# Rebalancing the interleave of feed-forward matmuls, attention chunks and norm work across TensorE, ScalarE, VectorE and GpSimd in a two-phase fused kernel

A Trainium2 kernel in raw Bass, reviewed for correctness before it was run.

## The reference

~~~python
import numpy as np
import jax
import jax.numpy as jnp
def _softmax(x, axis=-1):
    return jax.nn.softmax(x, axis=axis)
def _gelu(x):
    return jax.nn.gelu(x, approximate=True)
def _silu(x):
    return jax.nn.silu(x)
def _sigmoid(x):
    return jax.nn.sigmoid(x)
def _layernorm(x, axis=-1, eps=1e-05):
    m = jnp.mean(x, axis=axis, keepdims=True)
    v = jnp.var(x, axis=axis, keepdims=True)
    return (x - m) / jnp.sqrt(v + eps)
def _scatter_add(tgt, idx, src, axis=0):
    return tgt.at[idx].add(src)
def _segment_sum(src, seg, n):
    return jax.ops.segment_sum(src, seg, n)
kernel_name = 'mk_hybrid_d1_jaxref_r4_a2e620'
def setup_inputs(seed: int=0):
    np.random.seed(seed)
    _w = jnp.asarray
    def _L0_attn_a_setup():
        import jax, jax.numpy as jnp
        import numpy as np
        N_HEADS = 16
        EPS = 1e-06
        def _feature_map(x):
            return jax.nn.elu(x) + 1.0
        key = jax.random.key(seed)
        k1, k2, k3 = jax.random.split(key, 3)
        B, S, D = (1, 512, 256)
        x = jax.random.normal(k1, (B, S, D), dtype=jnp.float32)
        causal_mask = jnp.tril(jnp.ones((S, S), dtype=bool))[None, None]
        W_qkv = jax.random.normal(k2, (D, 3 * D), dtype=jnp.float32) / np.sqrt(D)
        W_out = jax.random.normal(k3, (D, D), dtype=jnp.float32) / np.sqrt(D)
        return {'x': x, 'causal_mask': causal_mask, 'W_qkv': W_qkv, 'W_out': W_out}
    _L0_attn_a_in = _L0_attn_a_setup()
    def _L0_attn_b_setup():
        import jax, jax.numpy as jnp
        import numpy as np
        import math
        B, S, DIM = (2, 512, 256)
        H, KVH = (16, 4)
        HD = DIM // H
        WINDOW = 64
        ROPE_BASE = 10000.0
        EPS = 1e-06
        def _rms_norm(v):
            return v * jax.lax.rsqrt(jnp.mean(v * v, axis=-1, keepdims=True) + EPS)
        def _rope_tables(seqlen, dtype):
            inv_freq = 1.0 / ROPE_BASE ** (jnp.arange(0, HD, 2, dtype=jnp.float32) / HD)
            t = jnp.arange(seqlen, dtype=jnp.float32)
            freqs = jnp.outer(t, inv_freq)
            return (jnp.cos(freqs).astype(dtype)[None, None], jnp.sin(freqs).astype(dtype)[None, None])
        def _apply_rotary(v, cos, sin):
            half = v.shape[-1] // 2
            v1, v2 = (v[..., :half], v[..., half:])
            return jnp.concatenate((v1 * cos + v2 * sin, -v1 * sin + v2 * cos), axis=-1)
        key = jax.random.key(seed)
        ks = jax.random.split(key, 6)
        s = 0.02
        return {'x': jax.random.normal(ks[0], (B, S, DIM), jnp.float32), 'Wq': jax.random.normal(ks[1], (DIM, DIM), jnp.float32) * s, 'Wk': jax.random.normal(ks[2], (KVH * HD, DIM), jnp.float32) * s, 'Wv': jax.random.normal(ks[3], (KVH * HD, DIM), jnp.float32) * s, 'Wo': jax.random.normal(ks[4], (DIM, DIM), jnp.float32) * s, 'q_gain': jnp.ones((H,), jnp.float32), 'pair_mix': jnp.tile(jnp.eye(2, dtype=jnp.float32), (H // 2, 1, 1)) + 0.01 * jax.random.normal(ks[5], (H // 2, 2, 2), jnp.float32)}
    _L0_attn_b_in = _L0_attn_b_setup()
    def _L0_ffn_setup():
        import jax, jax.numpy as jnp
        import numpy as np
        EPS = 1e-05
        def _quantize(W):
            gamma = jnp.mean(jnp.abs(W))
            return jnp.clip(jnp.round(W / (gamma + EPS)), -1.0, 1.0)
        key = jax.random.key(seed)
        k_x, k_w1, k_b1, k_w2, k_b2 = jax.random.split(key, 5)
        n_embd = 256
        d_ff = 4 * n_embd
        B, S = (4, 1024)
        bound1 = 1.0 / np.sqrt(n_embd)
        bound2 = 1.0 / np.sqrt(d_ff)
        x = jax.random.normal(k_x, (B, S, n_embd), dtype=jnp.float32)
        W1 = jax.random.uniform(k_w1, (d_ff, n_embd), jnp.float32, -bound1, bound1)
        b1 = jax.random.uniform(k_b1, (d_ff,), jnp.float32, -bound1, bound1)
        W2 = jax.random.uniform(k_w2, (n_embd, d_ff), jnp.float32, -bound2, bound2)
        b2 = jax.random.uniform(k_b2, (n_embd,), jnp.float32, -bound2, bound2)
        return {'x': x, 'W1': W1, 'b1': b1, 'W2': W2, 'b2': b2}
    _L0_ffn_in = _L0_ffn_setup()
    _d = {'L0_attn_a_x': _L0_attn_a_in['x'], 'L0_attn_a_causal_mask': _L0_attn_a_in['causal_mask'], 'L0_attn_a_W_qkv': _L0_attn_a_in['W_qkv'], 'L0_attn_a_W_out': _L0_attn_a_in['W_out'], 'L0_attn_b_Wq': _L0_attn_b_in['Wq'], 'L0_attn_b_Wk': _L0_attn_b_in['Wk'], 'L0_attn_b_Wv': _L0_attn_b_in['Wv'], 'L0_attn_b_Wo': _L0_attn_b_in['Wo'], 'L0_attn_b_q_gain': _L0_attn_b_in['q_gain'], 'L0_attn_b_pair_mix': _L0_attn_b_in['pair_mix'], 'L0_ffn_W1': _L0_ffn_in['W1'], 'L0_ffn_b1': _L0_ffn_in['b1'], 'L0_ffn_W2': _L0_ffn_in['W2'], 'L0_ffn_b2': _L0_ffn_in['b2']}
    _x0 = _d['L0_attn_a_x']
    _d['L0_attn_a_x'] = jax.random.normal(jax.random.fold_in(jax.random.key(seed), 1), (32, 512, 256), dtype=_x0.dtype)
    del _x0
    return _d
def reference(L0_attn_a_x, L0_attn_a_causal_mask, L0_attn_a_W_qkv, L0_attn_a_W_out, L0_attn_b_Wq, L0_attn_b_Wk, L0_attn_b_Wv, L0_attn_b_Wo, L0_attn_b_q_gain, L0_attn_b_pair_mix, L0_ffn_W1, L0_ffn_b1, L0_ffn_W2, L0_ffn_b2):
    def _L0_attn_a_ref(x, causal_mask, W_qkv, W_out):
        import jax, jax.numpy as jnp
        import numpy as np
        N_HEADS = 16
        EPS = 1e-06
        def _feature_map(x):
            return jax.nn.elu(x) + 1.0
        B, S, D = x.shape
        H = N_HEADS
        hd = D // H
        qkv = x @ W_qkv
        q, k, v = jnp.split(qkv, 3, axis=-1)
        def to_heads(t):
            return t.reshape(B, S, H, hd).transpose(0, 2, 1, 3)
        q, k, v = (to_heads(q), to_heads(k), to_heads(v))
        phi_q = _feature_map(q)
        phi_k = _feature_map(k)
        k_cum = jnp.cumsum(phi_k, axis=2)
        kv = jnp.einsum('bhsi,bhsj->bhsij', phi_k, v)
        kv_cum = jnp.cumsum(kv, axis=2)
        numer = jnp.einsum('bhsi,bhsij->bhsj', phi_q, kv_cum)
        denom = jnp.einsum('bhsi,bhsi->bhs', phi_q, k_cum) + EPS
        attn_out = numer / denom[..., None]
        attn_out = attn_out.transpose(0, 2, 1, 3).reshape(B, S, D)
        return attn_out @ W_out
    def _L0_attn_b_ref(x, Wq, Wk, Wv, Wo, q_gain, pair_mix):
        import jax, jax.numpy as jnp
        import numpy as np
        import math
        B, S, DIM = (2, 512, 256)
        H, KVH = (16, 4)
        HD = DIM // H
        WINDOW = 64
        ROPE_BASE = 10000.0
        EPS = 1e-06
        def _rms_norm(v):
            return v * jax.lax.rsqrt(jnp.mean(v * v, axis=-1, keepdims=True) + EPS)
        def _rope_tables(seqlen, dtype):
            inv_freq = 1.0 / ROPE_BASE ** (jnp.arange(0, HD, 2, dtype=jnp.float32) / HD)
            t = jnp.arange(seqlen, dtype=jnp.float32)
            freqs = jnp.outer(t, inv_freq)
            return (jnp.cos(freqs).astype(dtype)[None, None], jnp.sin(freqs).astype(dtype)[None, None])
        def _apply_rotary(v, cos, sin):
            half = v.shape[-1] // 2
            v1, v2 = (v[..., :half], v[..., half:])
            return jnp.concatenate((v1 * cos + v2 * sin, -v1 * sin + v2 * cos), axis=-1)
        bsz, seqlen, dim = x.shape
        q = (x @ Wq.T).reshape(bsz, seqlen, H, HD).transpose(0, 2, 1, 3)
        k = (x @ Wk.T).reshape(bsz, seqlen, KVH, HD).transpose(0, 2, 1, 3)
        v = (x @ Wv.T).reshape(bsz, seqlen, KVH, HD).transpose(0, 2, 1, 3)
        q = _rms_norm(q)
        k = _rms_norm(k)
        cos, sin = _rope_tables(seqlen, q.dtype)
        q = _apply_rotary(q, cos, sin)
        k = _apply_rotary(k, cos, sin)
        q = q * q_gain.astype(q.dtype)[None, :, None, None]
        rep = H // KVH
        k_full = jnp.repeat(k, rep, axis=1)
        v_full = jnp.repeat(v, rep, axis=1)
        pos = jnp.arange(seqlen)
        mask = (pos[:, None] >= pos[None, :]) & (pos[:, None] - pos[None, :] < WINDOW)
        scale = 1.0 / math.sqrt(HD)
        scores = jnp.einsum('bhqd,bhkd->bhqk', q, k_full) * scale
        scores = jnp.where(mask[None, None], scores, jnp.finfo(scores.dtype).min)
        att = jax.nn.softmax(scores, axis=-1)
        y = jnp.einsum('bhqk,bhkd->bhqd', att, v_full)
        yp = y.reshape(bsz, H // 2, 2, seqlen, HD)
        y = jnp.einsum('bpitd,poi->bpotd', yp, pair_mix.astype(y.dtype)).reshape(bsz, H, seqlen, HD)
        out = y.transpose(0, 2, 1, 3).reshape(bsz, seqlen, dim) @ Wo.T
        return out
    def _L0_ffn_ref(x, W1, b1, W2, b2):
        import jax, jax.numpy as jnp
        import numpy as np
        EPS = 1e-05
        def _quantize(W):
            gamma = jnp.mean(jnp.abs(W))
            return jnp.clip(jnp.round(W / (gamma + EPS)), -1.0, 1.0)
        Wq1 = _quantize(W1)
        Wq2 = _quantize(W2)
        h = jax.nn.relu(jnp.einsum('bsd,fd->bsf', x, Wq1) + b1)
        out = jnp.einsum('bsf,df->bsd', h, Wq2) + b2
        return out
    x = L0_attn_a_x
    x = x + _L0_attn_a_ref(_layernorm(x, axis=-1), L0_attn_a_causal_mask, L0_attn_a_W_qkv, L0_attn_a_W_out)
    x = x + _L0_ffn_ref(_layernorm(x, axis=-1), L0_ffn_W1, L0_ffn_b1, L0_ffn_W2, L0_ffn_b2)
    x = x + _L0_attn_b_ref(_layernorm(x, axis=-1), L0_attn_b_Wq, L0_attn_b_Wk, L0_attn_b_Wv, L0_attn_b_Wo, L0_attn_b_q_gain, L0_attn_b_pair_mix)
    x = x + _L0_ffn_ref(_layernorm(x, axis=-1), L0_ffn_W1, L0_ffn_b1, L0_ffn_W2, L0_ffn_b2)
    return x
_drawn_inputs = setup_inputs
def setup_inputs(seed=0):
    import zlib
    import numpy as np
    out = dict(_drawn_inputs(seed))
    spreads = {'L0_attn_b_q_gain': (1.0, 0.6)}
    factors = {'L0_attn_b_Wq': 8.0,
     'L0_attn_b_Wk': 8.0,
     'L0_attn_b_Wv': 8.0,
     'L0_attn_b_Wo': 8.0,
     'L0_attn_b_pair_mix': 8.0,
     'L0_ffn_b1': 8.0,
     'L0_ffn_b2': 8.0}
    for name, (base, spread) in spreads.items():
        noise = np.random.default_rng([zlib.crc32(name.encode()), seed]).standard_normal(out[name].shape)
        drawn = base * np.exp(spread * noise) if base else spread * noise
        out[name] = jnp.asarray(drawn.astype(out[name].dtype))
    for name, factor in factors.items():
        out[name] = (out[name] * factor).astype(out[name].dtype)
    return out
~~~

## The kernel before

This version passed the check below.

Parts that the change does not touch are left out, as marked.

~~~python
from contextlib import ExitStack
import numpy as np
import concourse.bass as bass
from concourse import mybir
ALU = mybir.AluOpType
ACT = mybir.ActivationFunctionType
X = mybir.AxisListType.X
F32 = mybir.dt.float32
F32R = mybir.dt.float32r
BF16 = mybir.dt.bfloat16
P = 128
NSEQ, S, D = 32, 512, 256
NT = S // P
KB = D // P
H, HD = 16, 16
HB = H // KB
HV = HD + 1
FF = 4 * D
FB = FF // P
KVH = 4
REP = H // KVH
W = 64
NBL = S // W
QK = (H + KVH) * HD
NB = QK + KVH * HD
SLOT = 4 * HD
LN_EPS, A_EPS, RMS_EPS, Q_EPS = 1e-5, 1e-6, 1e-6, 1e-5
MASKED = -1e30
ROOT_GUESS = 0x5F3759DF
SAFE_SCORE = 40.0
_WIDTHS = dict(ident=P, causal=P, heads=HB * HV, parity=2, kodd=W, keven=W, qodd=P, qeven=P,
# ... lines 32 to 36 left out
NCONST = _at
def constants():
# ... lines 39 to 52 left out
    put("qodd", np.where(np.tile(odd.T, (2, 1)), 0.0, MASKED))
    put("qeven", np.where(np.tile(even.T, (2, 1)), 0.0, MASKED))
# ... lines 55 to 63 left out
def build(nc, x, w_qkv, w_out, w_b, wo_b, gain, mix, w1, b1, w2, b2, const, out):
    with ExitStack() as ctx:
        def sb(name, shape, dt=F32):
            return ctx.enter_context(nc.sbuf_tensor(name, shape, dt))
        def sem(name):
            return ctx.enter_context(nc.semaphore(name))
        cst = sb("cst", [P, NCONST])
        C = {n: cst[:, a:b] for n, (a, b) in COL.items()}
# ... lines 72 to 150 left out
        Q = [ctx.enter_context(nc.psum_tensor(f"Q{n}", [P, S], F32)) for n in range(4)]
        HID = [ctx.enter_context(nc.psum_tensor(f"HID{n}", [P, S], F32)) for n in range(2)]
        Y = [ctx.enter_context(nc.psum_tensor(f"Y{n}", [P, S], F32)) for n in range(2)]
# ... lines 154 to 175 left out
        QKV_BANK = (2, 3, 0, 1)
        TURN_BANK = (2, 3, 0, 1)
# ... lines 178 to 180 left out
        N_LOADS = 11
        N_PREPARED = 24
# ... lines 183 to 249 left out
        def _(pe):
# ... lines 251 to 257 left out
                    for j, (a, b) in enumerate(((lh, rh), (lh, rl), (ll, rh))):
                        mm = pe.matmul(dst, a, b, start=(start and k == 0 and j == 0), stop=(last and k == n - 1 and j == 2))
                return mm
            def norm_transpose(n, turn, banks):
                for hf in range(2):
                    pe.wait_ge(n.normed, turn * NT + 2 * hf + 2)
                    for k in range(KB):
                        for t in range(2):
                            mm = pe.transpose(banks[hf][:, k * D + t * P:k * D + (t + 1) * P],
                                              n.xn[:, 2 * hf + t, k * P:(k + 1) * P], ident)
                    mm.then_inc(n.turned, 1)
            def f_norm(turn):
                if needed(turn * FB):
                    pe.wait_ge(f_act, turn * FB)
                norm_transpose(ff, turn, HID)
            def f_up(turn, fb):
                if fb == 0:
                    pe.wait_ge(ff.lo, turn * 2 + 2)
                if fb >= 2:
                    pe.wait_ge(f_act, turn * FB + fb - 1)
                for k in range(KB):
                    for j, src in enumerate((ff.xh, ff.xl)):
                        mm = pe.matmul(HID[fb % 2][:], w1t[:, k, fb * P:(fb + 1) * P], src[:, k, :],
                                       start=(k == 0 and j == 0), stop=(k == KB - 1 and j == 1))
                mm.then_inc(f_h, 1)
            def f_down(turn, fb):
                pe.wait_ge(f_lo, turn * FB + fb + 1)
                if fb == 0:
                    if needed(turn * 2):
                        pe.wait_ge(f_out, turn * 2)
                    for t in range(NT):
                        for j, b in enumerate((b2_h, b2_l)):
                            pe.matmul(Y[t // 2][:, (t % 2) * D:(t % 2 + 1) * D], ones_r[:], b[:],
                                      start=(t % 2 == 0 and j == 0), stop=False, skip_group_check=True)
                for t in range(NT):
                    for j, h in enumerate((f_hh, f_hl)):
                        mm = pe.matmul(Y[t // 2][:, (t % 2) * D:(t % 2 + 1) * D], h[:, fb % 2, t * P:(t + 1) * P],
                                       w2t[:, fb, :], start=False, stop=(fb == FB - 1 and j == 1), skip_group_check=True)
                mm.then_inc(f_w2, 1)
            def f_unit(turn, k):
                if turn is not None:
                    if k + 1 < FB:
                        f_up(turn, k + 1)
                    if k >= 0:
                        f_down(turn, k)
            def carried(turn, k):
                f_unit(turn, FB - 2 + k)
            def alone(own, carry, last):
                carried(carry, 0)
                carried(carry, 1)
                if own is not None:
                    f_norm(own)
                    for k in range(-1, FB if last else FB - 2):
                        f_unit(own, k)
# ... lines 312 to 323 left out
            def program(guarded):
                def phase1(s):
# ... lines 326 to 347 left out
                    def scores(ch, r):
                        if ch == 0 and r == 0:
                            pe.wait_ge(a_qz_s, (a + 1) * 4)
                            pe.wait_ge(a_ph, (a + 1) * 4)
                        if 4 * ch + r >= 2:
                            pe.wait_ge(a_sm, a * 16 + 4 * ch + r - 1)
                        rows = slice(32 * r, 32 * r + 32)
                        for k in range(KB):
                            mm = pe.matmul(Q[r % 2][:, k * 2 * P:(k + 1) * 2 * P].rearrange("p (e q) -> p e q", e=2),
                                           a_kT[rows, k, ch * P:(ch + 1) * P], a_qz[rows, k, :, ch * P:(ch + 1) * P],
                                           start=(k == 0), stop=(k == KB - 1), skip_group_check=True)
                        mm.then_inc(a_sc, 1)
                    def state(ch):
                        pe.wait_ge(a_v_s, a * NT + (NT if ch == 0 else ch + 1))
# ... lines 362 to 364 left out
                        for k in range(KB):
                            mm = pe.matmul(Q[3][:, k * HB * HV:(k + 1) * HB * HV].rearrange("p (h j) -> p h j", h=HB),
                                           a_kt[:, ch, k * P:(k + 1) * P], a_v[:, ch, k * HB:(k + 1) * HB, :],
                                           start=(ch == 0 and k == 0), stop=True, skip_group_check=True)
                        mm.then_inc(a_u, 1)
                    def numer(ch, r):
                        if r == 0:
# ... lines 372 to 388 left out
                        if r == 3:
                            mm.then_inc(a_o, 1)
                    def turn_y(ch):
                        pe.wait_ge(a_yn, a * NT + ch + 1)
                        for k in range(KB):
                            mm = pe.transpose(Q[2][:, k * P:(k + 1) * P], a_y[:, k * P:(k + 1) * P], ident)
                        mm.then_inc(a_t, 1)
                    def project(ch):
                        pe.wait_ge(a_l, a * NT + ch + 1)
                        three(Q[2][:, 0:D], lambda k: (a_yh[:, k, :], a_yl[:, k, :]),
# ... lines 399 to 414 left out
                    unit(-1)
                    qk(2)
                    qk(3)
                    unit(0)
                    for r in range(4):
                        scores(0, r)
                    state(0)
                    unit(1)
                    for ch in range(NT):
                        for r in range(4):
                            if ch + 1 < NT:
                                scores(ch + 1, r)
                            elif r == 2 and s.b is not None:
                                norm_for_b(s)
                            numer(ch, r)
                        if own is not None:
                            f_up(own, 3 + ch)
                        turn_y(ch)
                        if own is not None:
                            f_down(own, 2 + ch)
                        project(ch)
                        if ch + 1 < NT - 1:
                            state(ch + 1)
                def phase2(s):
                    b, n, own, carry = s.b, second_turn(s.b), first_turn(s.a), second_turn(s.c)
                    a_done = NSEQ if s.a is None else s.a + 1
                    def unit(k):
                        f_unit(own, k)
                    def qkv(t):
                        pe.wait_ge(at.lo, n * 2 + t // 2 + 1)
                        if t == 0:
                            pe.wait_ge(a_out, a_done * NT)
                            pe.wait_ge(a_st, a_done * 3)
                        if t == 2:
                            pe.wait_ge(at.lo, n * 2 + 2)
                        three(Q[QKV_BANK[t]][:, 0:NB],
                              lambda k: (at.xh[:, k, t * P:(t + 1) * P], at.xl[:, k, t * P:(t + 1) * P]),
                              lambda k: (wb_h[:, k, :], wb_l[:, k, :]), KB).then_inc(b_qkv, 1)
                    def turn_qk(t):
                        pe.wait_ge(b_lo, b * NT + t + 1)
                        for j in range(3):
# ... lines 456 to 462 left out
                            for r in range(2 if j == 2 else REP):
                                mm = pe.transpose(Q[TURN_BANK[turn % 4]][:, r * P:(r + 1) * P].bitcast(F32R),
                                                  src[:, r * P:(r + 1) * P], ident_r[:])
                            mm.then_inc(b_t, 1)
                    def keys(bl, g2, gp):
                        rows = slice(64 * g2, 64 * g2 + 64)
# ... lines 469 to 471 left out
                    def for_max(bl, g2, nk):
# ... lines 473 to 475 left out
                        for gp in range(2):
                            for rp in range(2):
                                mm = pe.matmul(dst[:, 2 * gp + rp, :],
                                               b_qT[64 * g2:64 * g2 + 64, gp, bl, rp * P:(rp + 1) * P],
                                               keys(bl, g2, gp), start=False, stop=True, skip_group_check=True)
                        mm.then_inc(b_mm, 1)
                    def scores(bl, g2):
                        if bl < NBL:
# ... lines 484 to 501 left out
                            if guarded:
                                for u in range(4):
                                    mm = pe.matmul(dst[:, u * P:(u + 1) * P],
                                                   b_m[:, bl % 2, 4 * g2 + u:4 * g2 + u + 1].broadcast_to([P, nk]),
                                                   neg_ident[:], start=False, stop=True, skip_group_check=True)
                            mm.then_inc(b_s, 1)
                    def numer(bl, g2):
                        nk = W if bl == 0 else P
# ... lines 510 to 526 left out
                        if g2:
                            mm.then_inc(b_o, 1)
                    def turn_y(t):
                        pe.wait_ge(b_yn, b * NBL + 2 * t + 2)
                        for e in range(2):
                            mm = pe.transpose(Q[2][:, e * P:(e + 1) * P], b_y[:, e, :], ident)
                        mm.then_inc(b_t2, 1)
                    def project(t):
                        pe.wait_ge(b_l2, b * NT + t + 1)
                        three(Q[2][:, 0:D], lambda k: (b_yh[:, k, :], b_yl[:, k, :]),
                              lambda k: (wob_h[:, k, :], wob_l[:, k, :]), 2).then_inc(b_pp, 1)
                    if b is None:
                        alone(own, carry, False)
                        norm_for_a(s)
                        return
                    qkv(0)
                    qkv(1)
                    qkv(2)
                    qkv(3)
                    carried(carry, 0)
                    if own is not None:
                        f_norm(own)
                    carried(carry, 1)
                    unit(-1)
                    turn_qk(0)
                    unit(0)
                    turn_qk(1)
                    turn_qk(2)
                    unit(1)
                    turn_qk(3)
                    scores(0, 0)
                    scores(0, 1)
                    for t in range(NT):
                        for bl in (2 * t, 2 * t + 1):
                            for g2 in range(2):
                                scores(bl + 1, g2)
                                numer(bl, g2)
                        if t == NT - 1 and s.next_a is not None:
                            norm_for_a(s)
                        if own is not None:
                            f_up(own, 3 + t)
                        turn_y(t)
                        if own is not None:
                            f_down(own, 2 + t)
                        project(t)
                norm_transpose(at, 0, Q)
                steps(pe, phase1, phase2)
            both_ways(pe, program)
        @block.scalar
        def _(act):
            def norm_hi(n, turn, banks):
                for hf in range(2):
                    act.wait_ge(n.turned, turn * 2 + hf + 1)
                    act.activation(n.xh[:, :, hf * D:(hf + 1) * D],
                                   banks[hf][:, :].rearrange("p (k n) -> p k n", k=KB), ACT.Copy).then_inc(n.hi, 1)
            def f_norm(turn):
                if needed(turn * FB):
                    act.wait_ge(f_h, turn * FB)
                norm_hi(ff, turn, HID)
            def f_relu(turn, fb):
                act.wait_ge(f_h, turn * FB + fb + 1)
                if needed(turn * FB + fb - 1):
                    act.wait_ge(f_lo, turn * FB + fb - 1)
                    act.wait_ge(f_w2, turn * FB + fb - 1)
                act.activation(f_r[:, fb % 2, :], HID[fb % 2][:], ACT.Relu, bias=b1c[:, fb:fb + 1]).then_inc(f_rr, 1)
                act.activation(f_hh[:, fb % 2, :], HID[fb % 2][:], ACT.Relu, bias=b1c[:, fb:fb + 1]).then_inc(f_act, 1)
            def alone(own, carry, last):
                if carry is not None:
# ... lines 595 to 611 left out
            def program(guarded):
                def phase1(s):
                    a, own, carry = s.a, second_turn(s.c), first_turn(s.b)
                    def relu(fb, turn=own):
                        if turn is not None:
                            f_relu(turn, fb)
                    def kv(t):
                        act.wait_ge(a_kv, a * NT + t + 1)
                        src, v_at = Q[2 + t % 2], D
                        if t < NT - 1:
                            if needed(a * (NT - 1) + t - 1):
                                act.wait_ge(a_kt_s, a * (NT - 1) + t - 1)
                            if t == 0 and needed(a * 4):
                                act.wait_ge(a_ph, a * 4)
                            act.activation(a_ek[:, t % 2, :], src[:, 0:D], ACT.Exp).then_inc(a_ek_s, 1)
                            act.activation(a_relu[:, t % 2, 0:D], src[:, 0:D], ACT.Relu).then_inc(a_rk_s, 1)
# ... lines 628 to 633 left out
                    def q_exp(m):
# ... lines 635 to 637 left out
                        if needed(a * 4 + m - 1):
                            act.wait_ge(a_ph, a * 4 + m - 1)
                        act.activation(a_eq[:, m % 2, :], Q[m % 2][:], ACT.Exp).then_inc(a_eq_s, 1)
                        act.activation(a_relu[:, m % 2, :], Q[m % 2][:], ACT.Relu).then_inc(a_rq_s, 1)
# ... lines 642 to 670 left out
                def phase2(s):
                    b, own, carry = s.b, first_turn(s.a), second_turn(s.c)
                    def relu(fb, turn=own):
                        if turn is not None:
                            f_relu(turn, fb)
# ... lines 676 to 708 left out
                        for g2 in range(2):
                            act.wait_ge(b_s, j * 2 + g2 + 1)
                            act.activation(b_p[0:nk, bl % 2, g2, :], Q[g2][0:nk, :], ACT.Exp).then_inc(b_ex, 1)
                    def y_hi(t):
                        act.wait_ge(b_t2, b * NT + t + 1)
                        if needed(b * NT + t):
                            act.wait_ge(b_pp, b * NT + t)
                        act.activation(b_yh[:].rearrange("p r (e q) -> p r e q", e=2),
                                       Q[2][:, 0:D].rearrange("p (e r q) -> p r e q", e=2, r=2), ACT.Copy).then_inc(b_h2, 1)
                    if b is None:
                        alone(own, carry, False)
                        norm_for_a(s)
                        return
                    squares(0)
                    squares(1)
                    squares(2)
                    squares(3)
                    relu(FB - 1, carry)
                    if own is not None:
                        f_norm(own)
                    stack_hi(0)
                    relu(0)
                    stack_hi(1)
                    evacuate(0)
                    stack_hi(2)
                    evacuate(1)
                    relu(1)
                    stack_hi(3)
                    evacuate(2)
                    evacuate(3)
                    exps(0)
                    relu(2)
                    for t in range(NT):
# ... lines 742 to 752 left out
        def _(dve):
# ... lines 754 to 772 left out
            for i in range(2):
                dve.tensor_scalar(mixed[:, i, :], wo[:, 0, :], mixc[:, i:i + 1], None, ALU.mult).then_inc(setup, 1)
            dve.wait_ge(setup, 4)
            for i in range(2):
                dve.scalar_tensor_tensor(out=mixed[:, i, :], in0=wo[:, 1, :], scalar=mixc[:, 2 + i:3 + i],
                                         in1=mixed[:, i, :], op0=ALU.mult, op1=ALU.add).then_inc(setup, 1)
            dve.wait_ge(setup, 6)
            dve.tensor_copy(wob_h[:], mixed).then_inc(prepared, 1)
# ... lines 781 to 784 left out
            dve.wait_ge(setup_pe, 1)
            dve.tensor_scalar(thr[:, 0:2], Q[0][:, 0:2], 1.0 / (FF * D), Q_EPS, ALU.mult, ALU.add).then_inc(setup, 1)
            dve.wait_ge(setup, 7)
            dve.tensor_scalar(thr[:, 2:4], thr[:, 0:2], -0.5, None, ALU.mult).then_inc(setup, 1)
            dve.wait_ge(setup, 8)
            dve.tensor_scalar(thr[:, 0:2], thr[:, 0:2], 0.5, None, ALU.mult).then_inc(setup, 1)
            dve.wait_ge(setup, 9)
            below = [t[:].rearrange("p k n -> p (k n)") for t in (x1, x2, at.xn, ff.xn)]
# ... lines 793 to 839 left out
            def norm_lo(n, turn, banks):
                for hf in range(2):
                    dve.wait_ge(n.hi, turn * 2 + hf + 1)
                    dve.tensor_tensor(n.xl[:, :, hf * D:(hf + 1) * D], banks[hf][:, :].rearrange("p (k n) -> p k n", k=KB),
                                      n.xh[:, :, hf * D:(hf + 1) * D], ALU.subtract).then_inc(n.lo, 1)
            def f_lo_part(turn, fb):
                if turn is not None:
                    dve.wait_ge(f_act, turn * FB + fb + 1)
                    if needed(turn * FB + fb - 1):
                        dve.wait_ge(f_w2, turn * FB + fb - 1)
                    dve.tensor_tensor(f_hl[:, fb % 2, :], f_r[:, fb % 2, :], f_hh[:, fb % 2, :], ALU.subtract).then_inc(f_lo, 1)
            def f_apply(turn, src):
                if turn is not None:
# ... lines 853 to 856 left out
            def f_finish(turn, src, dst):
                if turn is not None:
                    dve.wait_ge(f_w2, (turn + 1) * FB)
                    for y in range(2):
                        dve.tensor_tensor(dst[:, 2 * y:2 * y + 2, :], Y[y][:, :].rearrange("p (t n) -> p t n", t=2),
# ... lines 862 to 891 left out
            def program(guarded):
                def phase1(s):
                    a, own, carry = s.a, second_turn(s.c), first_turn(s.b)
                    turn_b = second_turn(s.b)
                    def k_phi(t):
                        dve.wait_ge(a_rk_s, a * (NT - 1) + t + 1)
                        if t == 0 and needed(a * 3):
                            dve.wait_ge(a_u, a * 3)
                        dve.scalar_tensor_tensor(out=a_kt[:, t, :], in0=a_ek[:, t % 2, :], scalar=1.0, in1=a_relu[:, t % 2, 0:D],
                                                 op0=ALU.min, op1=ALU.add).then_inc(a_kt_s, 1)
                    def phi(m):
                        dve.wait_ge(a_rq_s, a * 4 + m + 1)
                        if m == 0 and needed(a * NT):
                            dve.wait_ge(a_o, a * NT)
                        dst = (a_qT if m < 2 else a_kT)[:, m % 2, :]
                        dve.scalar_tensor_tensor(out=dst, in0=a_eq[:, m % 2, :], scalar=1.0, in1=a_relu[:, m % 2, :],
                                                 op0=ALU.min, op1=ALU.add).then_inc(a_ph, 1)
                    def mask(ch, tiles=range(4)):
                        if tiles[0] == 0 and needed(a * NT + ch - 1):
                            dve.wait_ge(a_o, a * NT + ch - 1)
                        for r in tiles:
                            dve.wait_ge(a_sc, a * 16 + 4 * ch + r + 1)
                            dve.tensor_tensor(a_s[:, ch % 2, r, :].rearrange("p (h q) -> p h q", h=4),
                                              Q[r % 2][:, :].rearrange("p (h q) -> p h q", h=4),
                                              causal.unsqueeze(1).broadcast_to([P, 4, P]), ALU.mult).then_inc(a_sm, 1)
                    def state(ch):
                        dve.wait_ge(a_u, a * 3 + ch + 1)
                        if needed(a * NT + ch):
                            dve.wait_ge(a_o, a * NT + ch)
                        dve.tensor_tensor(a_state[:, ch % 2, :].rearrange("p (k n) -> p k n", k=KB),
                                          Q[3][:, 0:KB * HB * HV].rearrange("p (k n) -> p k n", k=KB),
                                          C["heads"].unsqueeze(1).broadcast_to([P, KB, HB * HV]), ALU.mult).then_inc(a_st, 1)
                    def normalise(ch):
                        o = Q[2][:, 0:H * HV].rearrange("p (h j) -> p h j", h=H)
# ... lines 926 to 933 left out
                        dve.tensor_tensor(a_y[:].rearrange("p (h j) -> p h j", h=H), o[:, :, 0:HD],
                                          a_den[:, 1, :].unsqueeze(2).broadcast_to([P, H, HD]), ALU.mult).then_inc(a_yn, 1)
                    def y_lo(ch):
                        dve.wait_ge(a_h, a * NT + ch + 1)
# ... lines 938 to 949 left out
                            alone(own, x3, None, None, None, None, None, True)
                            finish_second(s)
                        else:
                            alone(own, x3, carry, lambda: finish_first(s), lambda: stats_for_b(s),
                                  lambda: norm_apply(at, turn_b, x2), lambda: norm_lo(at, turn_b, Q), False)
                        return
                    f_lo_part(carry, FB - 2)
                    f_apply(own, x3)
                    k_phi(0)
                    k_phi(1)
                    f_lo_part(carry, FB - 1)
                    k_phi(2)
                    f_norm_lo(own)
                    phi(0)
                    phi(1)
                    finish_first(s)
                    f_lo_part(own, 0)
                    phi(2)
                    phi(3)
                    mask(0)
                    state(0)
                    f_lo_part(own, 1)
                    for ch in range(NT):
                        if ch + 1 < NT:
                            mask(ch + 1, (0, 1))
                        f_lo_part(own, 2 + ch)
                        if ch + 1 < NT:
                            mask(ch + 1, (2, 3))
                        normalise(ch)
                        y_lo(ch)
                        if ch == NT - 1 and s.b is not None:
# ... lines 981 to 990 left out
                def phase2(s):
                    b, own, carry = s.b, first_turn(s.a), second_turn(s.c)
                    turn_a = first_turn(s.next_a)
                    def sums(t):
                        dve.wait_ge(b_sq_s, b * NT + t + 1)
                        if t == 0 and needed(b):
# ... lines 997 to 999 left out
                    def roots():
                        step = b * 12
                        dve.wait_ge(b_ss_s, (b + 1) * NT)
                        dve.tensor_scalar(b_var[:], b_ss[:], 1.0 / HD, RMS_EPS, ALU.mult, ALU.add).then_inc(b_ch, 1)
                        dve.wait_ge(b_ch, step + 1)
                        dve.tensor_scalar(b_root[:].bitcast(mybir.dt.int32), b_var[:].bitcast(mybir.dt.int32),
                                          -0.5, float(ROOT_GUESS), ALU.mult, ALU.add).then_inc(b_ch, 1)
                        dve.tensor_scalar(b_half[:], b_var[:], -0.5, None, ALU.mult).then_inc(b_ch, 1)
                        for n in range(3):
                            dve.wait_ge(b_ch, step + 3 * n + 3)
                            dve.tensor_tensor(b_step[:], b_root[:], b_root[:], ALU.mult).then_inc(b_ch, 1)
                            dve.wait_ge(b_ch, step + 3 * n + 4)
                            dve.tensor_tensor(b_step[:], b_step[:], b_half[:], ALU.mult).then_inc(b_ch, 1)
                            dve.wait_ge(b_ch, step + 3 * n + 5)
                            dve.scalar_tensor_tensor(out=b_root[:], in0=b_step[:], scalar=1.5, in1=b_root[:],
                                                     op0=ALU.add, op1=ALU.mult).then_inc(b_ch, 1)
                        dve.wait_ge(b_ch, step + 12)
                        if needed(b * NT):
                            dve.wait_ge(b_qn_s, b * NT)
                        dve.tensor_tensor(b_rs[:], b_root[:], gains[:].unsqueeze(1).broadcast_to([P, NT, H + KVH]),
                                          ALU.mult).then_inc(b_rs_s, 1)
                    def norm_qk(t):
                        dve.wait_ge(b_rs_s, b + 1)
# ... lines 1023 to 1026 left out
                        dve.tensor_tensor(b_qn[:, t % 2], Q[QKV_BANK[t]][:, 0:QK].rearrange("p (h j) -> p h j", j=HD),
                                          b_rs[:, t, :].unsqueeze(2).broadcast_to([P, H + KVH, HD]), ALU.mult).then_inc(b_qn_s, 1)
                    def cosines(t):
                        j = b * NT + t
                        dve.wait_ge(b_qn_s, j + 1)
                        if needed(j - 1):
                            dve.wait_ge(b_lo, j - 1)
                        dve.tensor_tensor(b_qr[:, t % 2], b_qn[:, t % 2], table("cos", t, 0, HD), ALU.mult).then_inc(b_rc_s, 1)
                    def rotate(t):
                        j = b * NT + t
# ... lines 1037 to 1065 left out
                    def normalise(bl):
# ... lines 1067 to 1073 left out
                        dve.tensor_tensor(b_y[:, bl % 2, :].rearrange("p (h j) -> p h j", j=HD), o[:, :, 0:HD],
                                          b_den[:, bl % 2, :].unsqueeze(2).broadcast_to([P, 2 * KVH, HD]), ALU.mult).then_inc(b_yn, 1)
                    def y_lo(t):
                        dve.wait_ge(b_h2, b * NT + t + 1)
                        dve.tensor_tensor(b_yl[:].rearrange("p r (e q) -> p r e q", e=2),
                                          Q[2][:, 0:D].rearrange("p (e r q) -> p r e q", e=2, r=2),
                                          b_yh[:].rearrange("p r (e q) -> p r e q", e=2), ALU.subtract).then_inc(b_l2, 1)
                    def residual(t):
                        dve.wait_ge(b_pp, b * NT + t + 1)
                        if t == 0 and needed(b * 16):
                            dve.wait_ge(stored, b * 16)
                        dve.tensor_tensor(x3[:, t, :], Q[2][:, 0:D], x2[:, t, :], ALU.add).then_inc(b_out, 1)
                    def f2_stats(t):
                        dve.wait_ge(b_out, b * NT + t + 1)
                        norm_stats(ff, second_turn(b), x3, [t])
                    if b is None:
                        alone(own, x1, None, None, lambda: stats_for_a(s), lambda: norm_apply(at, turn_a, x0),
                              lambda: norm_lo(at, turn_a, Q), False)
                        return
                    f_lo_part(carry, FB - 2)
                    f_apply(own, x1)
                    for t in range(NT):
                        sums(t)
                    roots()
                    norm_qk(0)
                    cosines(0)
                    norm_qk(1)
                    f_lo_part(carry, FB - 1)
                    rotate(0)
                    norm_qk(2)
                    f_norm_lo(own)
                    stack_lo(0)
                    cosines(1)
                    rotate(1)
                    norm_qk(3)
                    finish_second(s)
                    f_lo_part(own, 0)
                    cosines(2)
                    stack_lo(1)
                    rotate(2)
                    cosines(3)
                    rotate(3)
                    stack_lo(2)
                    f_lo_part(own, 1)
                    stack_lo(3)
                    for t in range(NT):
                        even_v(t)
                    for t in range(NT):
                        even_keys(t)
                    if guarded:
                        maxima(0)
                    for t in range(NT):
                        if guarded:
                            maxima(2 * t + 1)
                        f_lo_part(own, 2 + t)
                        normalise(2 * t)
                        if guarded and 2 * t + 2 < NBL:
                            maxima(2 * t + 2)
                        normalise(2 * t + 1)
                        y_lo(t)
                        if t == NT - 1 and s.next_a is not None:
                            norm_lo(at, turn_a, Q)
                        residual(t)
# ... lines 1137 to 1149 left out
        def _(pool):
# ... lines 1151 to 1156 left out
            def root(tmp, chain, start, dst, ready):
# ... lines 1158 to 1160 left out
                pool.wait_ge(chain, start + 2)
                pool.tensor_tensor(u, y, y, ALU.mult).then_inc(chain, 1)
                pool.wait_ge(chain, start + 3)
                pool.tensor_tensor(u, u, v, ALU.mult).then_inc(chain, 1)
                pool.wait_ge(chain, start + 4)
                pool.sem_inc(pool_gate)
                pool.tensor_scalar(u, u, -0.5, 1.5, ALU.mult, ALU.add).then_inc(chain, 1)
                pool.wait_ge(chain, start + 5)
                last = pool.tensor_tensor(dst, y, u, ALU.mult)
                last.then_inc(ready, 1)
            def norm_rstd(n, turn):
                pool.wait_ge(n.stats, (turn + 1) * NT)
                if needed(turn * NT):
                    pool.wait_ge(n.normed, turn * NT)
                pool.sem_inc(pool_gate)
                pool.tensor_scalar(n.tmp[:, 0, :], n.mv[:, :, 1], 1.0, LN_EPS, ALU.mult, ALU.add).then_inc(n.chain, 1)
                root(n.tmp, n.chain, turn * 5, n.rstd[:], n.ready)
            def program(guarded):
                def phase1(s):
                    a = s.a
                    def by_parity(m):
                        for e in range(2):
                            pool.wait_ge(a_ph, a * 4 + m + 1)
                            pool.sem_inc(pool_gate)
                            pool.tensor_scalar(a_qz[:, m, e, :], a_qT[:, m, :], C["parity"][:, e:e + 1], None,
                                               ALU.mult).then_inc(a_qz_s, 1)
                    if a is not None:
                        by_parity(0)
                        by_parity(1)
                    if s.b is not None:
                        norm_rstd(at, second_turn(s.b))
                    if a is not None:
                        norm_rstd(ff, first_turn(a))
                def phase2(s):
                    b = s.b
                    def sines(t):
                        j = b * NT + t
                        qn, dst = b_qn[:, t % 2], b_rsn[:, t % 2]
                        pool.wait_ge(b_qn_s, j + 1)
                        if needed(j - 1):
                            pool.wait_ge(b_qr_s, j - 1)
                        pool.tensor_tensor(dst[:, :, 0:HD // 2], qn[:, :, HD // 2:], table("sin", t, 0, HD // 2), ALU.mult)
                        pool.tensor_tensor(dst[:, :, HD // 2:], qn[:, :, 0:HD // 2], table("sin", t, HD // 2, HD),
                                           ALU.mult).then_inc(b_ro, 1)
                    if b is not None:
                        for t in range(NT):
# ... lines 1207 to 1230 left out
def kernel(**inputs):
# ... lines 1232 to 1239 left out
    aps = [nc.dram_tensor(n, a.shape, F32, kind="ExternalInput").ap() for n, a in arrays.items()]
    out = nc.dram_tensor("out", (NSEQ, S, D), F32, kind="ExternalOutput").ap()
# ... lines 1242 to 1245 left out
~~~

## The change

The change aims to fill waiting time on TensorE by cutting the feed-forward up and down projections into smaller pieces and placing them between attention matmuls. `f_up` can now issue one K block at a time and `f_down` two token tiles at a time, with the semaphore increment kept on the last piece. The carried feed-forward tail in phase 2 moves between the QKV tiles on all three engines involved. One half of the parity masking moves from GpSimd to VectorE, so the linear-attention scores can start sooner.

~~~diff
--- before.py
+++ after.py
@@ -269,32 +269,38 @@
             def f_norm(turn):
                 if needed(turn * FB):
                     pe.wait_ge(f_act, turn * FB)
                 norm_transpose(ff, turn, HID)
-            def f_up(turn, fb):
+            def f_up(turn, fb, blocks=range(KB)):
+                if turn is None:
+                    return
                 if fb == 0:
                     pe.wait_ge(ff.lo, turn * 2 + 2)
                 if fb >= 2:
                     pe.wait_ge(f_act, turn * FB + fb - 1)
-                for k in range(KB):
+                for k in blocks:
                     for j, src in enumerate((ff.xh, ff.xl)):
                         mm = pe.matmul(HID[fb % 2][:], w1t[:, k, fb * P:(fb + 1) * P], src[:, k, :],
                                        start=(k == 0 and j == 0), stop=(k == KB - 1 and j == 1))
-                mm.then_inc(f_h, 1)
-            def f_down(turn, fb):
+                if KB - 1 in blocks:
+                    mm.then_inc(f_h, 1)
+            def f_down(turn, fb, tiles=range(NT)):
+                if turn is None:
+                    return
                 pe.wait_ge(f_lo, turn * FB + fb + 1)
                 if fb == 0:
                     if needed(turn * 2):
                         pe.wait_ge(f_out, turn * 2)
                     for t in range(NT):
                         for j, b in enumerate((b2_h, b2_l)):
                             pe.matmul(Y[t // 2][:, (t % 2) * D:(t % 2 + 1) * D], ones_r[:], b[:],
                                       start=(t % 2 == 0 and j == 0), stop=False, skip_group_check=True)
-                for t in range(NT):
+                for t in tiles:
                     for j, h in enumerate((f_hh, f_hl)):
                         mm = pe.matmul(Y[t // 2][:, (t % 2) * D:(t % 2 + 1) * D], h[:, fb % 2, t * P:(t + 1) * P],
                                        w2t[:, fb, :], start=False, stop=(fb == FB - 1 and j == 1), skip_group_check=True)
-                mm.then_inc(f_w2, 1)
+                if NT - 1 in tiles:
+                    mm.then_inc(f_w2, 1)
             def f_unit(turn, k):
                 if turn is not None:
                     if k + 1 < FB:
                         f_up(turn, k + 1)
@@ -426,16 +432,16 @@
                                 scores(ch + 1, r)
                             elif r == 2 and s.b is not None:
                                 norm_for_b(s)
                             numer(ch, r)
-                        if own is not None:
-                            f_up(own, 3 + ch)
+                            if r in (0, 2):
+                                f_up(own, 3 + ch, [r // 2])
+                        f_down(own, 2 + ch, (0, 1))
                         turn_y(ch)
-                        if own is not None:
-                            f_down(own, 2 + ch)
-                        project(ch)
+                        f_down(own, 2 + ch, (2, 3))
                         if ch + 1 < NT - 1:
                             state(ch + 1)
+                        project(ch)
                 def phase2(s):
                     b, n, own, carry = s.b, second_turn(s.b), first_turn(s.a), second_turn(s.c)
                     a_done = NSEQ if s.a is None else s.a + 1
                     def unit(k):
@@ -540,11 +546,11 @@
                         norm_for_a(s)
                         return
                     qkv(0)
                     qkv(1)
+                    carried(carry, 0)
                     qkv(2)
                     qkv(3)
-                    carried(carry, 0)
                     if own is not None:
                         f_norm(own)
                     carried(carry, 1)
                     unit(-1)
@@ -560,15 +566,15 @@
                         for bl in (2 * t, 2 * t + 1):
                             for g2 in range(2):
                                 scores(bl + 1, g2)
                                 numer(bl, g2)
+                            if bl % 2 == 0:
+                                f_up(own, 3 + t)
                         if t == NT - 1 and s.next_a is not None:
                             norm_for_a(s)
-                        if own is not None:
-                            f_up(own, 3 + t)
+                        f_down(own, 2 + t, (0, 1))
                         turn_y(t)
-                        if own is not None:
-                            f_down(own, 2 + t)
+                        f_down(own, 2 + t, (2, 3))
                         project(t)
                 norm_transpose(at, 0, Q)
                 steps(pe, phase1, phase2)
             both_ways(pe, program)
@@ -720,11 +726,11 @@
                         norm_for_a(s)
                         return
                     squares(0)
                     squares(1)
+                    relu(FB - 1, carry)
                     squares(2)
                     squares(3)
-                    relu(FB - 1, carry)
                     if own is not None:
                         f_norm(own)
                     stack_hi(0)
                     relu(0)
@@ -905,8 +911,13 @@
                             dve.wait_ge(a_o, a * NT)
                         dst = (a_qT if m < 2 else a_kT)[:, m % 2, :]
                         dve.scalar_tensor_tensor(out=dst, in0=a_eq[:, m % 2, :], scalar=1.0, in1=a_relu[:, m % 2, :],
                                                  op0=ALU.min, op1=ALU.add).then_inc(a_ph, 1)
+                    def by_parity(m):
+                        dve.wait_ge(a_ph, a * 4 + m + 1)
+                        for e in range(2):
+                            dve.tensor_scalar(a_qz[:, m, e, :], a_qT[:, m, :], C["parity"][:, e:e + 1], None,
+                                              ALU.mult).then_inc(a_qz_s, 1)
                     def mask(ch, tiles=range(4)):
                         if tiles[0] == 0 and needed(a * NT + ch - 1):
                             dve.wait_ge(a_o, a * NT + ch - 1)
                         for r in tiles:
@@ -961,8 +972,9 @@
                     k_phi(2)
                     f_norm_lo(own)
                     phi(0)
                     phi(1)
+                    by_parity(1)
                     finish_first(s)
                     f_lo_part(own, 0)
                     phi(2)
                     phi(3)
@@ -1090,16 +1102,18 @@
                         alone(own, x1, None, None, lambda: stats_for_a(s), lambda: norm_apply(at, turn_a, x0),
                               lambda: norm_lo(at, turn_a, Q), False)
                         return
                     f_lo_part(carry, FB - 2)
+                    sums(0)
+                    sums(1)
                     f_apply(own, x1)
-                    for t in range(NT):
-                        sums(t)
+                    f_lo_part(carry, FB - 1)
+                    sums(2)
+                    sums(3)
                     roots()
                     norm_qk(0)
                     cosines(0)
                     norm_qk(1)
-                    f_lo_part(carry, FB - 1)
                     rotate(0)
                     norm_qk(2)
                     f_norm_lo(own)
                     stack_lo(0)
@@ -1117,9 +1131,8 @@
                     f_lo_part(own, 1)
                     stack_lo(3)
                     for t in range(NT):
                         even_v(t)
-                    for t in range(NT):
                         even_keys(t)
                     if guarded:
                         maxima(0)
                     for t in range(NT):
@@ -1185,9 +1198,8 @@
                             pool.tensor_scalar(a_qz[:, m, e, :], a_qT[:, m, :], C["parity"][:, e:e + 1], None,
                                                ALU.mult).then_inc(a_qz_s, 1)
                     if a is not None:
                         by_parity(0)
-                        by_parity(1)
                     if s.b is not None:
                         norm_rstd(at, second_turn(s.b))
                     if a is not None:
                         norm_rstd(ff, first_turn(a))
~~~

## The check

The check is the build for the chip, then a run in the instruction-level simulator with its race detector on. The run must end, and the outputs must be finite and agree with the reference within bounds. The ways it can end:

A. it passes
B. a data race: two accesses to the same memory (SBUF, PSUM or DRAM) that nothing orders, a PSUM bank conflict among them
C. a semaphore race: a wait that different increments can meet, or an increment or clear that is not ordered with a wait and can change what the wait sees
D. deadlock or hang: instructions wait on each other for ever, whether the build finds the cycle, the simulator stops, or the run times out
E. NaN or inf turns up in an output or on the way
F. wrong values: finite, but they differ from the reference by more than the check allows
G. a read of memory that was never written or still holds another tile's data, or an access out of bounds
H. the build refuses the kernel: no space, an operand or instruction that the hardware rules do not allow, or a check of the builder such as low-precision accumulation
I. the chip stops the program with an error

## The review, before the run

**Parity masking, `a_qz_s` with two producers (least trust).** GpSimd now adds 2 per sequence (`by_parity(0)`) and VectorE adds 2 (`by_parity(1)`). The only wait shown is `pe.wait_ge(a_qz_s, (a + 1) * 4)`, which needs all four.
- An increment for a+1 cannot stand in for a late one. Both producers follow `phi` of a+1, and its `m == 0` case waits `a_o >= (a+1)*NT`. TensorE raises that count only after passing the wait for a.
- The same chain protects `a_qz` and `a_qT` from being overwritten while still read.
- The engines write disjoint halves (m=0 and m=1).
- VectorE's read of its own `phi(1)` result is guarded by `dve.wait_ge(a_ph, a * 4 + m + 1)`. The Trainium skill's VectorE page says such a same-engine read needs a semaphore.

**Split `f_up`.** In phase 1, blocks [0] and [1] of `3+ch` go to `HID[fb % 2]` with `start` on the first matmul and `stop` on the last.
- Matmuls between them write Q only: scores to Q[0]/Q[1], numer to Q[2], the transposes for b to the Q banks. Each [P, 512] fp32 tensor is a whole bank. By the Trainium skill's PSUM page, a start clears bits only in its own bank, so the partial sum survives.
- `f_h` rises only for block 1, so `f_relu` cannot read a half sum.
- Per turn: f_up 0–2 before the loop, 3–6 inside, 7 carried, giving 8 = FB.

**Split `f_down`.** Only fb 2–5 are split, so the bias at `fb == 0` is issued once. Tiles (0,1) go to Y[0] and (2,3) to Y[1]. `f_w2` rises once, on the second piece, so reuse of `f_hh`/`f_hl` stays guarded.

**Deadlock from earlier waits.**
- `f_up(3+ch)` needs relu(1+ch). `f_lo_part(1+ch)` already consumed that before `normalise(ch-1)`, hence before `turn_y(ch-1)`. For ch=0 it is consumed before `mask(1)`. No new dependence on later PE work appears.
- `f_down(2+ch)` ahead of `turn_y(ch)` needs `f_lo_part(2+ch)`, which precedes `normalise(ch)` on VectorE. `turn_y` already implied it.
- The same argument holds for phase 2.

**`state(ch+1)` before `project(ch)`.** It writes Q[3], while projection uses Q[2]. VectorE's previous read of Q[3] is `state(ch)`, from the preceding trip or before the loop. The TensorE guard is in omitted lines, but the move does not alter the order of Q[3] accesses. The next phase waits `a_st >= a_done*3`.

**Phase 2 head.**
- PE: qkv(0), qkv(1), f_up(7), f_down(6), qkv(2), qkv(3).
- ACT: squares 0, 1, relu(7), squares 2, 3.
- DVE: f_lo(6), sums 0, 1, f_apply, f_lo(7), sums 2, 3.
- f_down(6) needs f_lo(6), which comes first on DVE. relu(7) needs f_up(7), which needs relu(5) only. f_lo(7) needs relu(7), and squares(2) follows relu(7). This closes with either one or two square buffers.
- `f_norm(own)` still waits `f_act >= own*FB` before overwriting HID. f_down(7) still follows it.

**`even_v`/`even_keys` interleaved.** Their bodies are omitted. A semaphore shared by both with waits on intermediate counts would be mis-satisfied. Separate semaphores, or waits on the total, are unaffected. Neither feeds the transposes or evacuations the other needs: ACT must evacuate tile 1 before `stack_hi(3)`, which precedes both.

**None handling.** `f_up` and `f_down` return before any wait when the turn is None. DVE `by_parity` runs only after the early return for a missing sequence.

**Numerics and shapes.** The parity mask is the same multiply on the same operands. The accumulation order within each bank is unchanged.

Chances: A 80, B 6, C 5, D 5, E 0.5, F 1.5, G 0.5, H 1, I 0.5.

Forecast: A.

## The result

The version passed the check.

## Why

The run ended without a race or a stall and its values agreed with the reference. Only the version before and this one were run. Every "would have" below is not run.

**Parity masking on two engines.** GpSimd now runs only `by_parity(0)` and adds 2 to `a_qz_s` per sequence. VectorE runs `by_parity(1)` and adds the other 2. The printed wait, `pe.wait_ge(a_qz_s, (a + 1) * 4)`, asks for the full total, so the order in which the two engines finish does not matter.
- Neither engine can run ahead into the next sequence. `phi(0)` waits on `a_o` for all earlier chunks, and TensorE reaches that count only after passing the `a_qz_s` wait.
- VectorE reads `a_qT[:, 1, :]`, which it has just written, behind `dve.wait_ge(a_ph, a * 4 + m + 1)`.
- Leaving `by_parity(1)` on GpSimd as well would give 6 per sequence, and the wait could pass before a later sequence's masks were written. A wait on 2 for one half alone could be met by either engine.

**Split `f_up`.** Block 0 and block 1 of one `fb` share `HID[fb % 2]`. `start` belongs to k = 0 and `stop` to k = KB - 1, whichever call issues them. The matmuls printed between the two pieces write Q banks and leave the open sum in HID alone; `norm_for_b` and most of `numer`, which also run there, are left out. `if KB - 1 in blocks` keeps one `f_h` increment per `fb`. An increment on both pieces would have let `f_relu` read half a sum.

The waits add nothing new. `f_up(3 + ch)` needs `f_act` at turn * FB + 2 + ch. The preceding `f_down(1 + ch)` on TensorE waited for `f_lo` at turn * FB + 2 + ch, and `f_lo_part` waits for that same `f_act`. For ch = 0 that `f_down(1)` sits in `unit(1)`, before the loop, taking `unit` in phase 1 as it is printed in phase 2.

**`f_down` ahead of `turn_y`.** It needs `f_lo_part(2 + ch)`. On VectorE this comes before `normalise(ch)`, and `turn_y(ch)` already waited for `normalise(ch)` through `a_yn`. The wait therefore moves earlier on TensorE but depends on nothing behind it. Phase 2 has the same order: `f_lo_part(own, 2 + t)` comes before `normalise(2 * t)`. The single `f_w2` increment on the piece holding tile NT - 1 protects `f_hh` and `f_hl`.

**`state(ch + 1)` before `project(ch)`.** The two use Q[3] and Q[2]. `turn_y(ch)` still stands before `state(ch + 1)`. For ch = 0 this orders VectorE's earlier read of Q[3], since `state(0)` precedes `normalise(0)`. For ch = 1 the place of VectorE's `state(1)` is left out.

**Head of phase 2.** `f_up(7)` waits only for relu(5). relu(7) now follows squares(1), and `f_lo_part(carry, FB - 1)` now precedes `sums(2)`. If there were a single square buffer, moving the VectorE line without the ScalarE line would have closed a cycle: `squares(3)` would wait for `sums(2)`, `sums(2)` would sit behind that `f_lo_part`, which would wait for relu(7), which would sit behind `squares(3)`.

**Not settled.** The bodies of `even_v`, `even_keys`, `squares` and `norm_for_b`, most of `numer`, and some guards of `state`, are left out. That their new order is safe rests on the passing run alone. No timing is shown, so whether any waiting time was filled is open.

## On a chip

The check gives no run time, so any gain on a chip is not run. The Trainium skill's SBUF page says that a VectorE instruction in a two-port mode and a GpSimd instruction lock each other out for a whole instruction. Running the two halves of the parity masking on these two engines may therefore overlap less than the code order suggests.

## The review in hindsight

The forecast was right. The deciding step was the one on the earlier waits: "No new dependence on later PE work appears." It came mainly from setting the moved waits beside what TensorE had already waited for or was about to wait for. For `f_down` the remark "`turn_y` already implied it", with the VectorE order given beside it, is the proof, and it holds even though ScalarE's loop is left out.

One link was weak. For `f_up` at ch = 0 the review says the relu result "is consumed before `mask(1)`". That is an order on VectorE, and no printed wait on TensorE covers any of mask(1) when `f_up(3, [0])` is issued. The line that closes it is on TensorE itself: `unit(1)` runs `f_down(1)` before the loop, and that waits for `f_lo` past the same relu. The conclusion stands.

The review also marked `even_v`/`even_keys` as resting on omitted bodies. That was the right degree of doubt.

## What to carry to other kernels

When work is moved earlier on one engine, list the waits it brings and check whether an earlier wait on that engine, or the very next one it was moved ahead of, already implied them; where neither did, trace the wait through the other engines for a new cycle. When a matmul group is cut into pieces, keep start on the first, stop and the increment that announces the finished sum on the last, and check that nothing between them starts in the same bank or writes the same bytes. When one semaphore gains a second producer, wait for the full total, or for a count that only one set of increments can meet, and show that neither producer can run into the next round.
